# A change to a kernel

A Trainium2 kernel in raw Bass. Each change is traced through the code before it is run; then its result is given, and at the end why.

## The inputs

The reference program's inputs, by name, type and shape:

~~~text
x: float32 [8, 96, 128, 128]
L0_conv_f_w: float32 [96, 96]
L0_conv_f_b: float32 [96]
L0_conv_v_w: float32 [96, 96]
L0_conv_v_b: float32 [96]
L0_conv_proj_w: float32 [96, 96]
L0_conv_proj_b: float32 [96]
L0_conv_sim_alpha: float32 [1]
L0_conv_sim_beta: float32 [1]
L0_ffn_W1: float32 [384, 96]
L0_ffn_b1: float32 [384]
L0_ffn_W2: float32 [96, 384]
L0_ffn_b2: float32 [96]
L1_conv_ln_gamma: float32 [96]
L1_conv_ln_beta: float32 [96]
L1_conv_dw_w1: float32 [96, 1, 3, 3]
L1_conv_dw_b1: float32 [96]
L1_conv_dw_w2: float32 [96, 1, 1, 5]
L1_conv_dw_b2: float32 [96]
L1_conv_dw_w3: float32 [96, 1, 5, 1]
L1_conv_dw_b3: float32 [96]
L1_conv_pw_w: float32 [96, 96, 1, 1]
L1_ffn_W1: float32 [384, 96]
L1_ffn_b1: float32 [384]
L1_ffn_W2: float32 [96, 384]
L1_ffn_b2: float32 [96]
~~~

## The kernel

This version passes the check below. Parts that the changes do not touch are left out, as marked.

~~~python
from contextlib import ExitStack
import concourse.bass as bass
from concourse import mybir
F32 = mybir.dt.float32
F16 = mybir.dt.float16
BF16 = mybir.dt.bfloat16
FP8 = mybir.dt.float8e5
U16 = mybir.dt.uint16
U32 = mybir.dt.uint32
ALU = mybir.AluOpType
ACT = mybir.ActivationFunctionType
AX_X = mybir.AxisListType.X
P = 128
B, C, H, W = 8, 96, 128, 128
HEADS, HD = 4, 24
M = 4
# ... lines 17 to 19 left out
NT = TOK // P
NK = 8
TPC = NT // NK
CH = TOK // NK
CW = TPC * C
HID = 4 * C
NJ = HID // P
HM = HEADS * M
BIGN = C + HM
# ... lines 29 to 40 left out
K_ID, K_HEAD, K_HMASK, K_SEL = 0, P, P + C, P + C + HM
K_CEN = K_SEL + P
K_SIDE = K_CEN + C
# ... lines 44 to 50 stand in the diff
        self.passed = ctx.enter_context(nc.semaphore(prefix + "passed"))
        self.sem = {n: ctx.enter_context(nc.semaphore(prefix + n)) for n in per}
    def __getitem__(self, name):
        return self.sem[name]
    def at(self, name, unit, pos):
        return unit.n * self.per[name] + pos + 1
# ... lines 57 to 102 left out
def ln_stats(pool, ev, tag, st, rstd, var, expo, unit, half, eps, gain, std=None):
# ... lines 104 to 107 left out
    earlier = unit if half else unit - 1
    if begun(earlier):
        pool.wait_ge(done, ev.at(tag, earlier, 1 - half))
    pool.tensor_scalar(var[:], st[:, o:o + n, 2], gain / C, eps, ALU.mult, ALU.add).then_inc(step, 1)
# ... lines 112 to 115 left out
    else:
        m.then_inc(step, 1)
        pool.wait_ge(step, ev.at(tag + "_s", unit, per_half * half + 1))
        pool.tensor_tensor(std[:, o:o + n], var[:], rstd[:, o:o + n], ALU.mult).then_inc(done, 1)
# ... lines 120 to 124 left out
class FeedForward:
    def __init__(self, nc, ctx, phase, ev, ring, xT, wts, idb):
        self.nc, self.ev, self.ring, self.xT, self.w, self.idb = nc, ev, ring, xT, wts, idb
        sb = lambda n, s, d: ctx.enter_context(nc.sbuf_tensor(phase + n, s, d))
# ... lines 129 to 136 left out
        self.st = sb("st2", [P, NT, 3], F32)
# ... lines 138 to 140 left out
    def pool_norm(self, pool, i, pair):
        ev, x = self.ev, self.x_of(i)
        first = 2 * pair
        pool.wait_ge(ev["ln2"], ev.at("ln2", i, pair // 2))
        for k in (first, first + 1):
            if k >= 2:
                pool.wait_ge(ev["norm2"], ev.at("norm2", i, k - 2))
            elif begun(i - 1):
                pool.wait_ge(ev["norm2"], ev.at("norm2", i - 1, NK - 2 + k))
            t = slice(k * TPC, (k + 1) * TPC)
            pool.tensor_tensor(self.xc[:, k % 2], x[:, k * CW:(k + 1) * CW].rearrange("p (t c) -> p t c", c=C),
                               per_token(self.st[:, t, 1], TPC), ALU.subtract).then_inc(ev["cen2"], 1)
        for k in (first, first + 1):
            pool.wait_ge(ev["cen2"], ev.at("cen2", i, k))
            if begun(i - 1):
                pool.wait_ge(ev["q8_full"], ev.at("q8_full", i - 1, k))
            t = slice(k * TPC, (k + 1) * TPC)
            pool.tensor_tensor(self.q8[:, t, :], self.xc[:, k % 2], per_token(self.rstd[:, t], TPC), ALU.mult,
                               saturate=False).then_inc(ev["norm2"], 1)
    def dve_hidden(self, dve, i, k):
        ev, b = self.ev, k % 2
# ... lines 162 to 169 left out
    def dve_y(self, dve, i, k):
        ev = self.ev
        dve.wait_ge(ev["y16"], ev.at("y16", i, k))
        y = self.y16[:, k % 2, :].rearrange("p (t c) -> p t c", c=C)
        dve.tensor_tensor(self.y16b[:, k % 2, :].rearrange("p (t c) -> p t c", c=C), y,
                          self.w["b2"][:].unsqueeze(1).to_broadcast([P, TPC, C]), ALU.add).then_inc(ev["yb"], 1)
# ... lines 176 to 179 left out
        ev, ring = self.ev, self.ring
# ... lines 181 to 185 left out
        bank = ring.bank("q8", k)
# ... lines 187 to 191 left out
        ev = self.ev
# ... lines 193 to 202 left out
        ev, ring, b = self.ev, self.ring, k % 2
# ... lines 204 to 207 left out
        bank = ring.bank("y", k)
# ... lines 209 to 218 left out
        ev = self.ev
# ... lines 220 to 226 left out
        ev = self.ev
# ... lines 228 to 235 left out
        self.nc, self.ev, self.ring, self.xT, self.w, self.idb = nc, ev, ring, xT, wts, idb
        sb = lambda n, s, d: ctx.enter_context(nc.sbuf_tensor(phase + n, s, d))
# ... lines 238 to 245 left out
        self.st = sb("st2", [P, NT, 3], F32)
        self.rstd = sb("rstd2", [P, NT], F32)
    def pe_hidden(self, pe, i, k, j):
        ev, n = self.ev, NJ * k + j
# ... lines 250 to 258 left out
        ev, n = self.ev, NJ * k + j
# ... lines 260 to 267 left out
        ev, b = self.ev, k % 2
# ... lines 269 to 276 left out
FFN_EVENTS = dict(x1=NK, bn2=NK, ln2=2, ln2_s=2, cen2=NK, norm2=NK, q8_full=NK, y_full=NK, c_full=NK, q8c=NK, hidden=NK, h16=NK,
                  relu=NK, hq=NK, y16=NK, yb=NK, x2=NK, cout=NK)
def load_ffn_weights(nc, sb, sem, blk_name, w1, b1, w2, b2, b2_column=False):
# ... lines 280 to 298 left out
        for d, s in ((out["w1"], e1), (out["w2"], e2), (out["b1"], eb1), (out["b2"], eb2)):
            dve.tensor_copy(d[:], s[:]).then_inc(cast, 1)
        dve.wait_ge(cast, 8)
# ... lines 302 to 315 stand in the diff
        sb = lambda n, s, d: ctx.enter_context(nc.sbuf_tensor(n, s, d))
        sem = lambda n: ctx.enter_context(nc.semaphore(n))
        front_uses, back_uses = [], []
        for s in range(FFN_SLOTS):
            if s + 1 < NK:
                back_uses.append(("q8", s + 1, 0, "q8c", s + 1))
            back_uses += [("c", k, -1, "cout", k) for k in C_AT_BEFORE.get(s, ())]
# ... lines 323 to 335 stand in the diff
                front_uses.append(("simT", SIMT_AT[s], 2, "simT", SIMT_AT[s]))
            if s == AGG_AT:
                front_uses.append(("agg", 0, 2, "gathered", 0))
            front_uses += [(stage, 0, 3, event, 0) for slot, stage, event in
                           ((SIDE_AT, "side", "sided"), (STD_AT, "std", "stdT"), (MEAN_AT, "pool", "pooled"), (CF_AT, "cf", "cfc"),
                            (CN2_AT, "cn2", "cn2c"), (CW_AT, "cw", "cwc")) if s == slot]
        back_uses.append(("q8", 0, 1, "q8c", 0))
        NX, NB = 2, 5
        NSQ = 4
# ... lines 345 to 351 stand in the diff
        xq_ld = [sem(f"A_xq_loaded{p}") for p in range(NX)]
        x2_done = [[sem(f"A_x2_stored{h}{p}") for p in range(2)] for h in range(2)]
        std_ld = [sem(f"A_std_row{p}") for p in range(NX)]
# ... lines 355 to 358 left out
        cst = sb("A_cst", [P, K_W], F32)
        idb = sb("A_idb", [P, P], BF16)
        ident = cst[:, K_ID:K_ID + P]
        headones = cst[0:C, K_HEAD:K_HEAD + C]
        hmask = cst[0:C, K_HMASK:K_HMASK + HM]
        hmask_one = cst[0:C + 1, K_HMASK:K_HMASK + HM]
        sel = cst[0:2, K_SEL:K_SEL + P]
        centring = cst[0:C, K_CEN:K_CEN + C]
# ... lines 367 to 372 stand in the diff
        wf_x = sb("A_wf_x", [C, C + 1], F32)
        wp_ext = sb("A_wp_ext", [C + 1, C + 1], F32)
        bp_ext = sb("A_bp_ext", [2, C + 1], F32)
# ... lines 376 to 379 left out
        xT = [sb(f"A_xT{p}", [P, NK * CW], F32) for p in range(NB)]
# ... lines 381 to 385 left out
        pooled = [sb(f"A_pooled{p}", [C + 1, HM], F32) for p in range(2)]
        cf, csq, cn2, cpow, chat = (sb("A_" + n, [C, M], F32) for n in ("cf", "csq", "cn2", "cpow", "chat"))
        c16 = sb("A_c16", [C, HM], F32)
# ... lines 389 to 396 stand in the diff
        guard = sb("A_guard", [P, NT], F32)
        sim32 = sb("A_sim32", [P, NT, 32], F32)
        simr = sb("A_simr", [P, NT, 32], F32)
        simT = [sb(f"A_simT{p}", [P, NK, P], F32) for p in range(2)]
        weight = sb("A_weight", [P, 2], F32)
        gathered = sb("A_gathered", [P, C + 1], F32)
        summed = sb("A_summed", [C + 1, HM], F32)
        rden = sb("A_rden", [P, 1], F32)
        aT4 = sb("A_aT4", [C + 1, TPC, 32], F32)
        pabd = sb("A_pabd", [P, CW], F32)
        st1 = sb("A_st1", [P, NT, 3], F32)
# ... lines 408 to 418 left out
        front = Ring(front_uses, [ctx.enter_context(nc.psum_tensor(f"A_fbank{p}", [P, 512], F32)) for p in range(4)])
        back = Ring(back_uses, [ctx.enter_context(nc.psum_tensor(f"A_bbank{p}", [P, 512], F32)) for p in range(2)])
        s_wc, s_wfc = front.bank("side", 0)[0:C, 0:2 * C], front.bank("side", 0)[0:C, 2 * C:3 * C]
        s_side, s_pool = front.bank("side", 0)[:, 0:C], front.bank("pool", 0)[0:C, 0:M]
# ... lines 423 to 425 left out
        s_val, s_pa = front.bank("val", 0)[0:C + 1, 0:HM], front.bank("pa", 0)[:, 0:C + 1]
        ff = SplitFeedForward(nc, ctx, "A_", ev, back, xT, wts, idb)
# ... lines 428 to 434 left out
        def _(sp):
# ... lines 436 to 470 left out
            def store_x2(i, h):
# ... lines 472 to 474 left out
                sp.dma_start(x2_dram[i.n, :, h * w:(h + 1) * w],
                             xT[i.buf(NB)][:, h * w:(h + 1) * w]).then_inc(x2_done[h][i.buf(2)], 16)
            def body(i):
                p, q3 = i - 1, i + 3
# ... lines 479 to 482 left out
                if q3.real:
                    sp.wait_ge(ev["stdT"], ev.at("stdT", q3, 0))
                    sp.sem_inc(ev.passed, 1)
                    sp.dma_start(xq[q3.buf(NX)][C:C + 1, :], std_row[:]).then_inc(std_ld[q3.buf(NX)], 16)
# ... lines 487 to 504 left out
        def _(pe):
# ... lines 506 to 536 left out
            def turn_sim(i, h):
                q = i + 2
                pe.wait_ge(ev["sim"], ev.at("sim", q, h))
# ... lines 540 to 546 left out
            def gather(i):
                q = i + 2
                pe.wait_ge(ev["simr"], ev.at("simr", q, 1))
# ... lines 550 to 554 left out
                m.then_inc(ev["agg"], 1)
            def sum_rows(i):
                q = i + 1
                pe.wait_ge(ev["gathered"], ev.at("gathered", q, 1))
                bank_free(front, i, "sum", 0)
                pe.matmul(s_sum, gathered[:], sel_rows, start=True, stop=False)
                pe.matmul(s_sum, ident[0:C + 1, 0:C + 1], pooled[q.buf(2)][:], start=False, stop=True).then_inc(ev["sum"], 1)
            def values(i):
                q = i + 1
                pe.wait_ge(ev["summed"], ev.at("summed", q, 0))
                bank_free(front, i, "val", 0)
                pe.matmul(s_val, wv_ext[:], summed[:], start=True, stop=True).then_inc(ev["val"], 1)
            def project(i):
                q = i + 1
                pe.wait_ge(ev["aT4"], ev.at("aT4", q, 0))
                bank_free(front, i, "pa", 0)
                pe.matmul(s_pa, aT4[:].rearrange("c t m -> c (t m)"), wp_ext[:], start=True, stop=False)
                pe.matmul(s_pa, sel, bp_ext[:], start=False, stop=True).then_inc(ev["pa"], 1)
            def side_sums(i):
                q = i + 3
                pe.wait_ge(ev["rmask"], ev.at("rmask", q, 1))
                bank_free(front, i, "side", 0)
                for t in range(NT):
                    j = t % TPC
                    m = pe.matmul(s_side[32 * j:32 * j + 32, :], rmask[:, t, :], xT[q.buf(NB)][:, t * C:(t + 1) * C],
                                  start=(t < TPC), stop=(t >= NT - TPC))
                m.then_inc(ev["side"], 1)
# ... lines 582 to 586 left out
                pe.transpose(s_std, std1[q.buf(NB)][:], ident).then_inc(ev["std_full"], 1)
            def centre(i, stage, out, lhs, rhs, needs):
                q = i + 3
# ... lines 590 to 597 stand in the diff
                bank_free(front, i, "out", k)
                pe.matmul(front.bank("out", k)[:, 0:CW], simT[q.buf(2)][:, k, :], pabd[:],
                          start=True, stop=True).then_inc(ev["out_full"], 1)
# ... lines 601 to 603 left out
                for t in range(TPC):
                    m = pe.transpose(back.bank("c", k)[0:C, t * P:(t + 1) * P], xc3[:, k // 4, (k % 4) * TPC + t, :], ident)
                m.then_inc(ev["c_full"], 1)
# ... lines 607 to 614 stand in the diff
                        ff.pe_hidden(pe, i, s, 0)
                        ff.pe_hidden(pe, i, s, 1)
                    for k in C_AT_BEFORE.get(s, ()):
                        if p.real:
                            c_turn(i, p, k)
                    bigs = BIG_AT.get(s, ()) if q2.real else ()
# ... lines 621 to 624 left out
                    if i.real and s < NK:
                        ff.pe_hidden(pe, i, s, 2)
                    for c in bigs[1:]:
# ... lines 628 to 641 stand in the diff
                        turn_sim(i, SIMT_AT[s])
                    if q2.real and s == AGG_AT:
                        gather(i)
                    if q3.real and s == SIDE_AT:
                        side_sums(i)
                    if q3.real and s == STD_AT:
                        turn_std(i)
                    if q3.real and s == MEAN_AT:
                        centre(i, "pool", s_pool, sides[:], sel_quarters, "sided")
                    if q3.real and s == CF_AT:
                        centre(i, "cf", s_cf, big_w[:, 0:C], pooled[q3.buf(2)][:, 0:M], "pooled")
                    if q3.real and s == CN2_AT:
                        centre(i, "cn2", s_cn2, headones, csq[:], "csq")
                    if q3.real and s == CW_AT:
                        centre(i, "cw", s_cw, wf_x[:], c16[:], "c16")
                    for k in C_AT.get(s, ()):
                        if i.real:
                            c_turn(i, i, k)
                if q1.real:
                    ff.pe_q8(pe, i, q1, 0)
            steps(pe, body)
        @block.scalar
        def _(act):
            act.wait_ge(setup, 16 * n_loads)
            def fwd(q, k):
# ... lines 667 to 670 left out
                act.activation(xT[q.buf(NB)][:, k * CW:(k + 1) * CW], front.bank("fwd", k)[:, 0:CW],
                               ACT.Copy).then_inc(ev["xT"], 1)
# ... lines 673 to 681 left out
            def turned_sim(q, h):
                act.wait_ge(ev["simT_full"], ev.at("simT_full", q, h))
                if begun(q - 1):
                    act.wait_ge(ev["gathered"], ev.at("gathered", q - 1, 1))
                act.activation(simT[q.buf(2)][:, 4 * h:4 * h + 4, :],
                               front.bank("simT", h)[:, :].rearrange("p (k n) -> p k n", k=4),
                               ACT.Copy, accum_out=weight[:, h:h + 1]).then_inc(ev["simT"], 1)
            def norm3(u, k):
                if u.n == 0 and k == 0:
                    act.wait_ge(taps_st, 32)
                if k % 4 == 0:
                    act.wait_ge(ev["ln3"], ev.at("ln3", u, k // 4))
# ... lines 694 to 704 left out
            def body(i):
                q1, q2, q3, q4, p = i + 1, i + 2, i + 3, i + 4, i - 1
                for s in range(FFN_SLOTS):
# ... lines 708 to 735 left out
                    if q3.real and s == SIDE_AT:
                        act.wait_ge(ev["side"], ev.at("side", q3, 0))
                        act.activation(sides[:], s_side, ACT.Copy).then_inc(ev["sided"], 1)
                    if q3.real and s == STD_AT:
                        act.wait_ge(ev["std_full"], ev.at("std_full", q3, 0))
# ... lines 741 to 744 left out
                    if q2.real and s in COS_AT:
                        h = COS_AT[s]
                        t = slice(h * NT // 2, (h + 1) * NT // 2)
                        act.wait_ge(ev["cos"], ev.at("cos", q2, h))
# ... lines 749 to 757 left out
        def _(dve):
# ... lines 759 to 764 left out
            dve.memset(sim32[:, :, HM:HM + 1], 1.0).then_inc(setup_dve, 1)
# ... lines 766 to 773 left out
            def bn(u, k, src, dst, stats):
                dve.wait_ge(ev[src], ev.at(src, u, k))
                for t in range(0, TPC, 2):
                    m = pair_stats(dve, stats, xT[u.buf(NB)], k * TPC + t)
                m.then_inc(ev[dst], 1)
            def pooled_tokens(q):
                dve.wait_ge(ev["pool"], ev.at("pool", q, 0))
                dve.tensor_copy(pooled[q.buf(2)][0:C, :].rearrange("c (h m) -> c h m", m=M),
                                s_pool.unsqueeze(1).to_broadcast([C, HEADS, M])).then_inc(ev["pooled"], 1)
            def centre_features(q):
# ... lines 784 to 786 left out
                dve.tensor_tensor(csq[:], cf[:], cf[:], ALU.mult).then_inc(ev["csq"], 1)
            def norms(q, c):
                dve.wait_ge(ev["big"], ev.at("big", q, c))
                dve.tensor_reduce(n2[:, c * HM:(c + 1) * HM], sq[:, c % NSQ].rearrange("p t (h d) -> p (t h) d", d=HD),
                                  AX_X, ALU.add).then_inc(ev["n2"], 1)
                if c % 4 == 3:
                    h = c // 4
                    v = slice(h * 4 * HM, (h + 1) * 4 * HM)
# ... lines 795 to 797 left out
                    dve.tensor_scalar(seed[:, v].bitcast(U32), n2c[:, v].bitcast(U32), -0.5, SEED_BITS, ALU.mult,
                                      ALU.add).then_inc(ev["seed"], 1)
            def cosines(q, h):
                dve.wait_ge(ev["rn"], ev.at("rn", q, h))
                n = NT // 2
                t, u = slice(h * n, (h + 1) * n), slice(h * n * HEADS, (h + 1) * n * HEADS)
                g3 = rn[:, u].rearrange("p (t h) -> p t h", h=HEADS)
                dve.tensor_tensor(g3, g3, guard[:, t].unsqueeze(2).to_broadcast([P, n, HEADS]),
                                  ALU.min).then_inc(ev["guarded"], 1)
                dve.wait_ge(ev["guarded"], ev.at("guarded", q, h))
                d3 = dots[:, t, :].rearrange("p t (h m) -> p (t h) m", m=M)
                dve.tensor_tensor(d3, d3, rn[:, u].unsqueeze(2).to_broadcast([P, n * HEADS, M]),
                                  ALU.mult).then_inc(ev["cos"], 1)
            def similarity(q, h):
# ... lines 812 to 833 stand in the diff
                dve.wait_ge(ev["agg"], ev.at("agg", q, 0))
                dve.tensor_copy(gathered[:, 0:C], s_agg).then_inc(ev["gathered"], 1)
            def sum_out(q):
                dve.wait_ge(ev["sum"], ev.at("sum", q, 0))
                dve.tensor_copy(summed[:], s_sum).then_inc(ev["summed"], 1)
            def own_heads(q):
                dve.wait_ge(ev["val"], ev.at("val", q, 0))
                dve.tensor_tensor(aT4[:, :, 0:HM], s_val.unsqueeze(1).to_broadcast([C + 1, TPC, HM]),
                                  hmask_one.unsqueeze(1).to_broadcast([C + 1, TPC, HM]), ALU.mult).then_inc(ev["aT4"], 1)
            def projected(q):
# ... lines 844 to 853 stand in the diff
                dve.tensor_tensor(v, front.bank("out", k)[:, 0:CW], v, ALU.add).then_inc(ev["x1"], 1)
            def join_taps():
                w1 = raw_taps[:, 0:TAPS1 * 3].rearrange("c (b d) -> c d b", b=TAPS1)
# ... lines 857 to 861 left out
                for a in range(TAPS3):
                    dve.wait_ge(taps_made, 2 + a)
                    v = middle[:, :, a:a + TAPS1]
                    dve.scalar_tensor_tensor(v, w1, w3[:, a:a + 1], v, ALU.mult, ALU.add).then_inc(taps_made, 1)
# ... lines 866 to 868 left out
                for e in range(2):
                    n = 4 + TAPS3 + 2 * e
                    last2 = edges[:, 0, :, P - 2:P] if e == 0 else edges[:, 1, :, 0:2]
                    pair = lambda a: w3[:, a:a + 2].unsqueeze(1).to_broadcast([C, 3, 2])
                    one = lambda b: w1[:, :, b:b + 1].to_broadcast([C, 3, 2])
                    dve.tensor_tensor(tap_sums[:, e], one(1), pair(1 if e == 0 else 2), ALU.mult).then_inc(taps_made, 1)
                    dve.tensor_tensor(last2, one(0 if e == 0 else 2), pair(2 if e == 0 else 1),
                                      ALU.mult).then_inc(taps_made, 1)
# ... lines 877 to 879 left out
                        m.then_inc(taps_made, 1)
            def body(i):
                q1, q2, q3, q4, p = i + 1, i + 2, i + 3, i + 4, i - 1
# ... lines 883 to 894 stand in the diff
                    if i.real and s >= 1:
                        ff.dve_y(dve, i, s - 1)
# ... lines 897 to 917 stand in the diff
                        pooled_tokens(q3)
                    if q3.real and s == CF_AT:
                        centre_features(q3)
                    if q3.real and s == CN2_AT:
                        dve.wait_ge(ev["cn2"], ev.at("cn2", q3, 0))
                        dve.tensor_scalar(cn2[:], s_cn2, NORM_EPS2, None, ALU.max).then_inc(ev["cn2c"], 1)
                    if q3.real and s == CW_AT:
                        dve.wait_ge(ev["cw"], ev.at("cw", q3, 0))
# ... lines 926 to 928 left out
        def _(pool):
            pool.wait_ge(setup_dve, n_setup)
            def ln1(q, half):
                pool.wait_ge(ev["bn1"], ev.at("bn1", q, 4 * half + 3))
                ln_stats(pool, ev, "ln1", st1, rstd1[q.buf(NB)], var[0], expo, q, half, EPS_C, 1.0,
                         std=std1[q.buf(NB)])
            def ln2(q, half):
                pool.wait_ge(ev["bn2"], ev.at("bn2", q, 4 * half + 3))
                if begun(q - 1):
                    pool.wait_ge(ev["norm2"], ev.at("norm2", q - 1, 4 * half + 3))
                ln_stats(pool, ev, "ln2", ff.st, ff.rstd, var[1], expo, q, half, EPS_T, 1.0)
            def ln3(i, half):
                pool.wait_ge(ev["bn3"], ev.at("bn3", i, 4 * half + 3))
                if begun(i - 1):
                    pool.wait_ge(ev["norm3"], ev.at("norm3", i - 1, 4 * half + 3))
                earlier = i if half else i - 1
                if begun(earlier):
                    pool.wait_ge(ev["ln3"], ev.at("ln3", earlier, 1 - half))
                n = NT // 2
                w = slice(half * n, (half + 1) * n)
                pool.tensor_scalar(var[2][:], st3[:, w, 2], (1.0 + EPS_L1) / C, EPS_L1 * EPS_C, ALU.mult,
                                   ALU.add).then_inc(ev["ln3_s"], 1)
                pool.tensor_scalar(less3[:], st3[:, w, 1], -1.0, 0.0, ALU.mult, ALU.add).then_inc(ev["ln3_s"], 1)
                pool.wait_ge(ev["ln3_s"], ev.at("ln3_s", i, 3 * half + 1))
                pool.tensor_tensor(rstd3[:, w], var[2][:], expo[:, 0:n], ALU.pow).then_inc(ev["ln3_s"], 1)
                pool.wait_ge(ev["ln3_s"], ev.at("ln3_s", i, 3 * half + 2))
                pool.tensor_tensor(shift3[:, w], less3[:], rstd3[:, w], ALU.mult).then_inc(ev["ln3"], 1)
            def r_by_side(q, h):
                pool.wait_ge(ev["ln1"], ev.at("ln1", q, h))
                if begun(q - 1):
                    pool.wait_ge(ev["side"], ev.at("side", q - 1, 0))
                n = NT // 2
                w = slice(h * n, (h + 1) * n)
                pool.tensor_tensor(rmask[:, w, 2 * h:2 * h + 2], rstd1[q.buf(NB)][:, w].unsqueeze(2).to_broadcast([P, n, 2]),
                                   side.unsqueeze(1).to_broadcast([P, n, 2]), ALU.mult).then_inc(ev["rmask"], 1)
            def scaled_sim(q, h):
                pool.wait_ge(ev["sim"], ev.at("sim", q, h))
                n = NT // 2
                w = slice(h * n, (h + 1) * n)
                pool.tensor_tensor(simr[:, w, 0:HM], sim32[:, w, 0:HM],
                                   rstd1[q.buf(NB)][:, w].unsqueeze(2).to_broadcast([P, n, HM]), ALU.mult).then_inc(ev["simr"], 1)
            def centres(q):
                pool.wait_ge(ev["cn2c"], ev.at("cn2c", q, 0))
                pool.tensor_tensor(cpow[:], cn2[:], expo[0:C, 0:M], ALU.pow).then_inc(ev["cpow"], 1)
                pool.wait_ge(ev["cpow"], ev.at("cpow", q, 0))
                pool.tensor_tensor(chat[:], cf[:], cpow[:], ALU.mult).then_inc(ev["chat"], 1)
                pool.wait_ge(ev["chat"], ev.at("chat", q, 0))
                pool.tensor_tensor(c16[:].rearrange("c (h m) -> c h m", m=M),
                                   chat[:].unsqueeze(1).to_broadcast([C, HEADS, M]),
                                   hmask.rearrange("c (h m) -> c h m", m=M), ALU.mult).then_inc(ev["c16"], 1)
            def inverse_norms(q, h):
                v, w = slice(h * 4 * HM, (h + 1) * 4 * HM), slice(h * NT // 2, (h + 1) * NT // 2)
                steps_of = 11
                pool.wait_ge(ev["seed"], ev.at("seed", q, h))
                pool.tensor_scalar(guard[:, w], rstd1[q.buf(NB)][:, w], NORM_EPS2 ** -0.5, None, ALU.mult)
                n, a = n2c[:, v], newton[:, 2, :]
                ys = [seed[:, v], newton[:, 0, :], newton[:, 1, :], rn[:, v]]
                for t in range(3):
                    y, o = ys[t], steps_of * h + 4 * t
                    if t:
                        pool.wait_ge(ev["rn_s"], ev.at("rn_s", q, o - 1))
                    pool.tensor_tensor(a, y, y, ALU.mult).then_inc(ev["rn_s"], 1)
                    pool.wait_ge(ev["rn_s"], ev.at("rn_s", q, o))
                    pool.tensor_tensor(a, a, n, ALU.mult).then_inc(ev["rn_s"], 1)
                    pool.wait_ge(ev["rn_s"], ev.at("rn_s", q, o + 1))
                    pool.tensor_scalar(a, a, -0.5, 1.5, ALU.mult, ALU.add).then_inc(ev["rn_s"], 1)
                    pool.wait_ge(ev["rn_s"], ev.at("rn_s", q, o + 2))
# ... lines 996 to 1028 stand in the diff
                    r_by_side(q4, 0)
            steps(pool, body)
def phase_b(nc, valid, dwb, strip_dram, edge_dram, x3_dram, y3_dram, last):
    with ExitStack() as ctx:
        sb = lambda n, s, d: ctx.enter_context(nc.sbuf_tensor("B_" + n, s, d))
        ps = lambda n, s: ctx.enter_context(nc.psum_tensor("B_" + n, s, F32))
        HB = B // 2
        NB, NY = 5, 4
        PAD = TAPS2 // 2
        ev = Events(nc, ctx, "B_", dict(rows=2, mid=2, first=2, sums=2 * (TAPS2 - 1)))
# ... lines 1039 to 1140 left out
        def _(dve):
# ... lines 1142 to 1149 left out
            dve.tensor_tensor(row_bias[:], s_sums, coefs[:, :, 0], ALU.mult).then_inc(biases, 1)
            dve.tensor_tensor(col_bias[:], s_sums, coefs[:, :, 1], ALU.mult).then_inc(biases, 1)
            dve.wait_ge(biases, 2)
            dve.tensor_tensor(col_bias[:], col_bias[:], coefs[:, :, 2], ALU.add).then_inc(biases, 1)
            def tap(c, t, h):
# ... lines 1155 to 1159 left out
                dve.scalar_tensor_tensor(y, mid[c.buf(2)][:, half(h), t:t + W], coefs[:, c.n, 3 + t:4 + t], y,
                                         ALU.mult, ALU.add).then_inc(ev["sums"], 1)
# ... lines 1162 to 1168 left out
class RowFeedForward(SplitFeedForward):
    def __init__(self, nc, ctx, phase, ev, ring, xT, wts, idb):
        self.nc, self.ev, self.ring, self.xT, self.w, self.idb = nc, ev, ring, xT, wts, idb
        sb = lambda n, s, d: ctx.enter_context(nc.sbuf_tensor(phase + n, s, d))
# ... lines 1173 to 1179 left out
        self.st = sb("st2", [P, NT, 3], F32)
        self.rstd = sb("rstd2", [P, NT], F32)
        self.shift = sb("shift2", [P, NT], F32)
    def act_norm(self, act, i, k):
        ev = self.ev
        if k % 4 == 0:
            act.wait_ge(ev["ln2"], ev.at("ln2", i, k // 4))
# ... lines 1187 to 1193 left out
        ev, ring = self.ev, self.ring
# ... lines 1195 to 1199 left out
        bank = ring.bank("q8", k)
# ... lines 1201 to 1205 left out
        ev, ring, b = self.ev, self.ring, k % 2
# ... lines 1207 to 1210 left out
        bank = ring.bank("y", k)
# ... lines 1212 to 1216 left out
        ev = self.ev
# ... lines 1218 to 1224 left out
        ev = self.ev
# ... lines 1226 to 1228 left out
class LastBuffers:
    NB = 4
    EARLY = {64: "weights", 68: "x0", 72: "t0", 76: "x1", 80: "t1"}
    def __init__(self, nc, ctx, consts, pw_t, w1, b1, w2, b2, x2_dram, x3_dram):
        self.consts, self.pw_t, self.x2_dram, self.x3_dram = consts, pw_t, x2_dram, x3_dram
        sb = lambda n, s, d: ctx.enter_context(nc.sbuf_tensor(n, s, d))
# ... lines 1235 to 1242 left out
        self.cst = sb("C_cst", [P, P], F32)
# ... lines 1244 to 1248 left out
        self.xT = [sb(f"C_xT{p}", [P, NK, CW], F32) for p in range(self.NB)]
# ... lines 1250 to 1262 left out
        for side in range(2):
# ... lines 1264 to 1267 left out
    def sp_early(self, sp, c):
        what = self.EARLY.get(c)
        if what == "weights":
            sp.dma_start(self.cst[:], self.consts[:, 0:P]).then_inc(self.setup, 16)
# ... lines 1272 to 1275 left out
def phase_c(nc, bufs, y3_dram, out_dram):
    with ExitStack() as ctx:
        sb = lambda n, s, d: ctx.enter_context(nc.sbuf_tensor(n, s, d))
        sem = lambda n: ctx.enter_context(nc.semaphore(n))
        front_uses, back_uses = [], []
# ... lines 1281 to 1290 left out
        ev = Events(nc, ctx, "C_", dict(x1=NK, bn2=NK, ln2=2, ln2_s=6, norm2=NK, q8_full=NK, y_full=NK, c_full=NK, q8c=NK,
                                        hidden=NJ * NK, h16=NJ * NK, relu=NK, hq=NK, y16=NK, yb=NK, out=NK, pw_full=NK,
                                        turn_full=NK, gate=NK, out_st0=1, out_st1=1))
        NB, HR = LastBuffers.NB, RB // 2
# ... lines 1295 to 1297 left out
        cst, idb, pw, expo, var, less = bufs.cst, bufs.idb, bufs.pw, bufs.expo, bufs.var, bufs.less
        xT, x3q, y3q, gated, outq = bufs.xT, bufs.x3q, bufs.y3q, bufs.gated, bufs.outq
        xT_flat = [t[:].rearrange("p k w -> p (k w)") for t in xT]
        front = Ring(front_uses, [ctx.enter_context(nc.psum_tensor(f"C_fbank{p}", [P, 512], F32)) for p in range(2)])
        back = Ring(back_uses, [ctx.enter_context(nc.psum_tensor(f"C_bbank{p}", [P, 512], F32)) for p in range(4)])
        ff = RowFeedForward(nc, ctx, "C_", ev, back, xT_flat, wts, idb)
# ... lines 1304 to 1355 left out
        def _(pe):
# ... lines 1357 to 1381 left out
            def c_turn(i, k):
                pe.wait_ge(ev["x1"], ev.at("x1", i, k))
# ... lines 1384 to 1428 left out
        def _(dve):
            dve.wait_ge(setup, 32)
            dve.tensor_copy(idb[:], cst[:]).then_inc(setup_dve, 1)
            dve.memset(expo[:], -0.5).then_inc(setup_dve, 1)
            ffn_dve(dve)
            def gate(q, k):
# ... lines 1435 to 1441 left out
                dve.tensor_tensor(rows(gated[:, k % 2, :]), rows(front.bank("pw", k)[0:C, 0:CH])[:, ::-1, :],
                                  group(x3q[q.buf(2)], k), ALU.mult).then_inc(ev["gate"], 1)
            def x4(q, k):
# ... lines 1445 to 1448 left out
                dve.tensor_tensor(v, front.bank("turn", k)[:, 0:CW], v, ALU.add).then_inc(ev["x1"], 1)
            def stats(q, k):
                if k % 4 == 0 and begun(q - 1):
                    dve.wait_ge(ev["ln2"], ev.at("ln2", q - 1, k // 4))
                dve.wait_ge(ev["x1"], ev.at("x1", q, k))
                for t in range(0, TPC, 2):
                    m = pair_stats(dve, ff.st, ff.x_of(q), k * TPC + t)
                m.then_inc(ev["bn2"], 1)
            def out(i, k):
                if k % 4 == 0 and begun(i - 1):
                    n = f"out_st{k // 4}"
                    dve.wait_ge(ev[n], ev.at(n, i - 1, 0) * 16)
                dve.wait_ge(ev["c_full"], ev.at("c_full", i, k))
                dve.wait_ge(ev["yb"], ev.at("yb", i, k))
                dve.tensor_tensor(group(outq, k), rows(back.bank("c", k)[0:C, 0:CH]), rows(ff.y16b[:, k % 2, :]),
                                  ALU.add).then_inc(ev["out"], 1)
# ... lines 1465 to 1481 left out
        def _(pool):
            pool.wait_ge(setup_dve, 2)
            def norm_terms(q, half):
                n = NT // 2
                o = half * n
                pool.wait_ge(ev["bn2"], ev.at("bn2", q, 4 * half + 3))
# ... lines 1488 to 1492 left out
                if begun(earlier):
                    pool.wait_ge(ev["ln2"], ev.at("ln2", earlier, 1 - half))
                    pool.sem_inc(ev.passed, 1)
                pool.tensor_scalar(var[:], ff.st[:, o:o + n, 2], 1.0 / C, EPS_T, ALU.mult, ALU.add).then_inc(ev["ln2_s"], 1)
                pool.tensor_scalar(less[:], ff.st[:, o:o + n, 1], -1.0, 0.0, ALU.mult, ALU.add).then_inc(ev["ln2_s"], 1)
# ... lines 1498 to 1502 left out
                pool.tensor_tensor(ff.shift[:, o:o + n], less[:], ff.rstd[:, o:o + n], ALU.mult).then_inc(ev["ln2"], 1)
# ... lines 1504 to 1509 left out
def metaformer_kernel(nc, x, consts, wf_t, wf, bf, wv_t, bv, wp_t, bp, alpha, beta, w1_0, b1_0, w2_0, b2_0,
# ... lines 1511 to 1516 left out
    phase_a(nc, consts, x, wf_t, wf, bf, wv_t, bv, wp_t, bp, alpha, beta, w1_0, b1_0, w2_0, b2_0,
            gamma, beta_ln, dw13, strip_dram, edge_dram, x2_dram, x3_dram)
    with ExitStack() as ctx:
        bufs = LastBuffers(nc, ctx, consts, pw_t, w1_1, b1_1, w2_1, b2_1, x2_dram, x3_dram)
        phase_b(nc, valid, dwb, strip_dram, edge_dram, x3_dram, y3_dram, bufs)
        phase_c(nc, bufs, y3_dram, out)
def kernel(**inputs):
# ... lines 1524 to 1528 left out
    consts = np.zeros((P, K_W), np.float32)
    consts[:, K_ID:K_ID + P] = np.eye(P, dtype=np.float32)
    for h in range(HEADS):
        consts[h * HD:(h + 1) * HD, K_HEAD + h * HD:K_HEAD + (h + 1) * HD] = 1
        consts[h * HD:(h + 1) * HD, K_HMASK + h * M:K_HMASK + (h + 1) * M] = 1
    consts[0, K_SEL + HM:K_SEL + P:32] = 1
    for t in range(TPC):
        consts[1, K_SEL + 32 * t + HM:K_SEL + 32 * t + 32] = 1
    consts[C, K_HMASK:K_HMASK + HM] = 1
    consts[1, K_ROW + C] = 1
# ... lines 1539 to 1544 stand in the diff
    w3 = a["L1_conv_dw_w3"][:, 0, :, 0]
    dw13 = np.ascontiguousarray(np.concatenate([a["L1_conv_dw_w1"][:, 0].reshape(C, TAPS1 * 3), w3], axis=1))
    row = P - 1 - np.arange(P)[None, :] + np.arange(TAPS3)[:, None] - TAPS3 // 2
# ... lines 1548 to 1551 left out
    named = [
        ("x", a["x"]), ("consts", consts),
# ... lines 1554 to 1568 left out
~~~

## The check

Each version is built for the chip and then run in the instruction-level simulator with its race detector on. The run must end, and the outputs must be finite and agree with the reference within bounds. A version can fail by a data race, a semaphore race, a deadlock, NaN or inf, wrong values, a read of memory that it has not written, or a refusal by the build. The simulator fills memory that was never written with NaN and refuses most reads of bytes that still belong to an earlier tile.

## Change 1, to the kernel above

~~~diff
--- before.py
+++ after.py
@@ -44,7 +44,8 @@
 K_ROW = K_SIDE + 2
 K_ROWS = K_ROW + C + 1
 K_QUARTERS = K_ROWS + HM
-K_W = K_QUARTERS + M
+K_BLOCK = K_QUARTERS + M
+K_W = K_BLOCK + TPC
 class Events:
     def __init__(self, nc, ctx, prefix, per):
         self.per = per
@@ -302,14 +303,15 @@
     return out, sp_part, dve_part, cast
 BIG_AT = {0: (0, 1), 1: (2, 3), 2: (4, 5), 3: (6, 7)}
 FWD_AT = {6: (0, 1), 7: (2, 3, 4), 8: (5, 6, 7)}
-OUT_AT = {3: (0, 1), 4: (2, 3), 5: (4, 5), 6: (6, 7)}
+OUT_AT, OUT_LATE = {3: (0, 1), 4: (2, 3), 5: (4, 5)}, {0: (6, 7)}
+BN1_AT, BN1_LATE = {7: (0, 1), 8: (2, 3, 4)}, {0: (5, 6, 7)}
 C_AT_BEFORE = {0: (2, 3), 4: (4, 5), 5: (6, 7)}
 C_AT = {8: (0, 1)}
 COS_AT = {3: 0, 5: 1}
 SIM_AT = {4: 0, 6: 1}
-SIMT_AT = {5: 0, 7: 1}
-SIDE_AT, STD_AT, MEAN_AT, CF_AT, CN2_AT, CW_AT = 2, 2, 3, 4, 5, 8
-AGG_AT, SUM_AT, VAL_AT, PA_AT = 8, 0, 1, 2
+SIMT_AT = {6: 0, 8: 1}
+SIDE_AT, STD_AT, MEAN_AT, CF_AT, CN2_AT, CW_AT = 3, 3, 4, 5, 6, 8
+AGG_AT, GATHER_AT, SUM_AT, VAL_AT, HEADS_AT, PA_AT = 8, 0, 0, 1, 2, 2
 NORM3_AT, NORM3_LATE = {7: (0, 1), 8: (2, 3)}, {2: (4, 5), 3: (6, 7)}
 def phase_a(nc, consts, x, wf_t, wf, bf, wv_t, bv, wp_t, bp, alpha, beta, w1, b1, w2, b2, gamma, beta_ln, dw13, strip_dram, edge_dram, x2_dram, x3_dram):
     with ExitStack() as ctx:
@@ -323,13 +325,14 @@
             if s >= 1:
                 back_uses.append(("y", s - 1, 0, "y16", s - 1))
             back_uses += [("c", k, 0, "cout", k) for k in C_AT.get(s, ())]
-            if s == VAL_AT:
-                front_uses.append(("val", 0, 1, "aT4", 0))
             front_uses += [("big", c, 2, "big", c) for c in BIG_AT.get(s, ())]
+            front_uses += [("out", k, 0, "x1", k) for k in OUT_LATE.get(s, ())]
             front_uses += [("out", k, 1, "x1", k) for k in OUT_AT.get(s, ())]
             front_uses += [("fwd", k, 4, "xT", k) for k in FWD_AT.get(s, ())]
             if s == SUM_AT:
                 front_uses.append(("sum", 0, 1, "summed", 0))
+            if s == VAL_AT:
+                front_uses.append(("val", 0, 1, "aT4", 0))
             if s == PA_AT:
                 front_uses.append(("pa", 0, 1, "pabd", 0))
             if s in SIMT_AT:
@@ -345,7 +348,7 @@
         ev = Events(nc, ctx, "A_", dict(FFN_EVENTS, hidden=NJ * NK, h16=NJ * NK,
                     xT=NK, bn1=NK, ln1=2, ln1_s=4, pooled=1, cf=1, cfc=1, csq=1, cn2=1, cn2c=1, cpow=1, chat=1,
                     c16=1, cw=1, cwc=1, big=NK, n2=NK, n2c=2, seed=2, rn_s=22, rn=2, guarded=2, cos=2, sig=2, mx=2, eq=2,
-                    tie=6, only=2, sim=2, simr=2, simT=2, side=1, sided=1, pool=1, agg=1, gathered=2, sum=1, summed=1, val=1,
+                    tie=2 * (M - 2), only=2, sim=2, simr=2, simT=2, side=1, sided=1, pool=1, agg=1, gathered=2, sum=1, summed=1, val=1,
                     rden=1, aT4=1, pa=1, pabd=1, bn3=NK,
                     ln3=2, ln3_s=6, norm3=NK, fwd_full=NK, big_full=NK, simT_full=2, out_full=NK,
                     std_full=1, stdT=1, rmask=2, x3_st0=1, x3_st1=1))
@@ -367,6 +370,7 @@
         side = cst[:, K_SIDE:K_SIDE + 2]
         sel_rows = cst[:, K_ROWS:K_ROWS + HM]
         sel_quarters = cst[:, K_QUARTERS:K_QUARTERS + M]
+        own_block = cst[:, K_BLOCK:K_BLOCK + TPC]
         w_raw = sb("A_w_raw", [C, 2 * C], F32)
         big_w = sb("A_big_w", [C + 1, BIGN], F32)
         wv_ext = sb("A_wv_ext", [C + 1, C + 1], F32)
@@ -389,8 +393,7 @@
         sq = sb("A_sq", [P, NSQ, TPC, C], F32)
         dots = sb("A_dots", [P, NT, HM], F32)
         sim = sb("A_sim", [P, NT, HM], F32)
-        eq = sb("A_eq", [P, NT * HEADS, M], F32)
-        taken = sb("A_taken", [P, NT * HEADS, M - 1], F32)
+        eq = sb("A_eq", [P, NT * HEADS, M * (M - 2) + 1], F32)
         n2, n2c, rn, mx = (sb("A_" + n, [P, NT * HEADS], F32) for n in ("n2", "n2c", "rn", "mx"))
         seed = sb("A_seed", [P, NT * HEADS], F32)
         newton = sb("A_newton", [P, 3, NT // 2 * HEADS], F32)
@@ -590,8 +593,7 @@
                 pe.wait_ge(ev[needs], ev.at(needs, q, 0))
                 bank_free(front, i, stage, 0)
                 pe.matmul(out, lhs, rhs, start=True, stop=True).then_inc(ev[stage], 1)
-            def out(i, k):
-                q = i + 1
+            def out(i, q, k):
                 if k == 0:
                     pe.wait_ge(ev["pabd"], ev.at("pabd", q, 0))
                     pe.wait_ge(ev["simT"], ev.at("simT", q, 1))
@@ -607,8 +609,6 @@
             def body(i):
                 q1, q2, q3, q4, p = i + 1, i + 2, i + 3, i + 4, i - 1
                 for s in range(FFN_SLOTS):
-                    if q1.real and s == VAL_AT:
-                        values(i)
                     if i.real and s + 1 < NK:
                         ff.pe_q8(pe, i, i, s + 1)
                     if i.real and s < NK:
@@ -628,14 +628,19 @@
                         big(i, c)
                     if i.real and s >= 1 and bigs:
                         ff.pe_y(pe, i, s - 1)
+                    for k in OUT_LATE.get(s, ()):
+                        if i.real:
+                            out(i, i, k)
                     for k in OUT_AT.get(s, ()):
                         if q1.real:
-                            out(i, k)
+                            out(i, q1, k)
                     for k in FWD_AT.get(s, ()):
                         if q4.real:
                             fwd(i, k)
                     if q1.real and s == SUM_AT:
                         sum_rows(i)
+                    if q1.real and s == VAL_AT:
+                        values(i)
                     if q1.real and s == PA_AT:
                         project(i)
                     if q2.real and s in SIMT_AT:
@@ -812,22 +817,23 @@
                 n = NT // 2
                 t, u = slice(h * n, (h + 1) * n), slice(h * n * HEADS, (h + 1) * n * HEADS)
                 s3 = sim[:, t, :].rearrange("p t (h m) -> p (t h) m", m=M)
-                e = eq[:, u, :]
+                e = eq[:, u, 0:M]
                 dve.wait_ge(ev["sig"], ev.at("sig", q, h))
                 dve.tensor_reduce(mx[:, u], s3, AX_X, ALU.max).then_inc(ev["mx"], 1)
                 dve.wait_ge(ev["mx"], ev.at("mx", q, h))
                 dve.tensor_tensor(e, s3, mx[:, u].unsqueeze(2).to_broadcast([P, n * HEADS, M]),
                                   ALU.is_equal).then_inc(ev["eq"], 1)
                 dve.wait_ge(ev["eq"], ev.at("eq", q, h))
-                dve.tensor_copy(taken[:, u, 0], e[:, :, 0]).then_inc(ev["tie"], 1)
                 for m in range(1, M - 1):
-                    dve.wait_ge(ev["tie"], ev.at("tie", q, (M - 1) * h + m - 1))
-                    dve.tensor_tensor(taken[:, u, m], taken[:, u, m - 1], e[:, :, m], ALU.max).then_inc(ev["tie"], 1)
-                dve.wait_ge(ev["tie"], ev.at("tie", q, (M - 1) * h + M - 2))
-                dve.tensor_tensor(e[:, :, 1:M], e[:, :, 1:M], taken[:, u, :], ALU.is_gt).then_inc(ev["only"], 1)
+                    if m > 1:
+                        dve.wait_ge(ev["tie"], ev.at("tie", q, (M - 2) * h + m - 2))
+                    dve.tensor_tensor(eq[:, u, M * m], eq[:, u, M * (m - 1)], e[:, :, m], ALU.max).then_inc(ev["tie"], 1)
+                dve.wait_ge(ev["tie"], ev.at("tie", q, (M - 2) * h + M - 3))
+                dve.tensor_tensor(e[:, :, 1:M], e[:, :, 1:M], eq[:, u, 0:M * (M - 2) + 1:M], ALU.is_gt).then_inc(ev["only"], 1)
                 dve.wait_ge(ev["only"], ev.at("only", q, h))
-                dve.tensor_tensor(sim32[:, t, 0:HM], sim[:, t, :], e.rearrange("p (t h) m -> p t (h m)", h=HEADS),
-                                  ALU.mult).then_inc(ev["sim"], 1)
+                dve.tensor_tensor(sim32[:, t, 0:HM].rearrange("p t (h m) -> p t h m", m=M),
+                                  sim[:, t, :].rearrange("p t (h m) -> p t h m", m=M),
+                                  e.rearrange("p (t h) m -> p t h m", h=HEADS), ALU.mult).then_inc(ev["sim"], 1)
             def gather_out(q):
                 dve.wait_ge(ev["simT"], ev.at("simT", q, 1))
                 dve.tensor_tensor(gathered[:, C:C + 1], weight[:, 0:1], weight[:, 1:2], ALU.add).then_inc(ev["gathered"], 1)
@@ -844,10 +850,10 @@
                 dve.wait_ge(ev["pa"], ev.at("pa", q, 0))
                 dve.reciprocal(rden[:], s_pa[:, C:C + 1]).then_inc(ev["rden"], 1)
                 dve.wait_ge(ev["rden"], ev.at("rden", q, 0))
-                for t in range(TPC):
-                    g = slice(32 * t, 32 * t + 32)
-                    m = dve.tensor_scalar(pabd[g, t * C:(t + 1) * C], s_pa[g, 0:C], rden[g, :], None, ALU.mult)
-                m.then_inc(ev["pabd"], 1)
+                dve.scalar_tensor_tensor(pabd[:].rearrange("p (t c) -> p t c", c=C),
+                                         s_pa[:, 0:C].unsqueeze(1).to_broadcast([P, TPC, C]), rden[:],
+                                         own_block.unsqueeze(2).to_broadcast([P, TPC, C]),
+                                         ALU.mult, ALU.mult).then_inc(ev["pabd"], 1)
             def x1(q, k):
                 dve.wait_ge(ev["out_full"], ev.at("out_full", q, k))
                 v = xT[q.buf(NB)][:, k * CW:(k + 1) * CW]
@@ -883,12 +889,14 @@
                 if i.n == -3:
                     join_taps()
                 for s in range(FFN_SLOTS):
-                    if q1.real and s == VAL_AT:
+                    if q1.real and s == HEADS_AT:
                         own_heads(q1)
                     if q2.real and s in COS_AT:
                         cosines(q2, COS_AT[s])
                     if i.real and s < NK:
                         ff.dve_hidden(dve, i, s)
+                    if q1.real and s == GATHER_AT:
+                        gather_out(q1)
                     for c in BIG_AT.get(s, ()):
                         if q2.real:
                             norms(q2, c)
@@ -897,21 +905,28 @@
                         if (s - 1) % 4 == 0 and begun(i - 1):
                             dve.wait_ge(ev["ln3"], ev.at("ln3", i - 1, (s - 1) // 4))
                         bn(i, s - 1, "x2", "bn3", st3)
+                    for k in OUT_LATE.get(s, ()):
+                        if i.real:
+                            x1(i, k)
                     for k in OUT_AT.get(s, ()):
                         if q1.real:
                             x1(q1, k)
-                    for k in FWD_AT.get(s, ()):
-                        if q4.real:
-                            bn(q4, k, "xT", "bn1", st1)
+                    if q2.real and s in SIM_AT:
+                        similarity(q2, SIM_AT[s])
+                    for k in OUT_LATE.get(s, ()):
+                        if i.real:
+                            bn(i, k, "x1", "bn2", ff.st)
                     for k in OUT_AT.get(s, ()):
                         if q1.real:
                             bn(q1, k, "x1", "bn2", ff.st)
+                    for k in BN1_AT.get(s, ()):
+                        if q4.real:
+                            bn(q4, k, "xT", "bn1", st1)
+                    for k in BN1_LATE.get(s, ()):
+                        if q3.real:
+                            bn(q3, k, "xT", "bn1", st1)
                     if q1.real and s == PA_AT:
                         projected(q1)
-                    if q2.real and s in SIM_AT:
-                        similarity(q2, SIM_AT[s])
-                    if q2.real and s == AGG_AT:
-                        gather_out(q2)
                     if q1.real and s == SUM_AT:
                         sum_out(q1)
                     if q3.real and s == MEAN_AT:
@@ -996,33 +1011,34 @@
                     pool.tensor_tensor(ys[t + 1], y, a, ALU.mult).then_inc(ev["rn_s"] if t < 2 else ev["rn"], 1)
             def body(i):
                 q1, q2, q3, q4, p = i + 1, i + 2, i + 3, i + 4, i - 1
+                if p.real:
+                    ln3(p, 1)
+                if i.real:
+                    ln2(i, 1)
+                    ff.pool_norm(pool, i, 2)
                 if q3.real:
                     ln1(q3, 1)
                     r_by_side(q3, 1)
+                if q2.real:
+                    inverse_norms(q2, 0)
+                    pool.wait_ge(ev["rn"], ev.at("rn", q2, 0))
                 if i.real:
-                    ff.pool_norm(pool, i, 2)
-                if p.real:
-                    ln3(p, 1)
-                for h in range(2):
-                    if q2.real:
-                        inverse_norms(q2, h)
-                        pool.wait_ge(ev["rn"], ev.at("rn", q2, h))
-                    if i.real and h == 0:
-                        ff.pool_norm(pool, i, 3)
+                    ff.pool_norm(pool, i, 3)
+                if q2.real:
+                    inverse_norms(q2, 1)
+                    pool.wait_ge(ev["rn"], ev.at("rn", q2, 1))
                 if i.real:
                     ln3(i, 0)
                 if q2.real:
                     scaled_sim(q2, 0)
                 if q1.real:
                     ln2(q1, 0)
+                    ff.pool_norm(pool, q1, 0)
                 if q3.real:
                     centres(q3)
-                if q1.real:
-                    ff.pool_norm(pool, q1, 0)
                 if q2.real:
                     scaled_sim(q2, 1)
                 if q1.real:
-                    ln2(q1, 1)
                     ff.pool_norm(pool, q1, 1)
                 if q4.real:
                     ln1(q4, 0)
@@ -1539,6 +1555,8 @@
     for t in range(TPC):
         consts[32 * t:32 * t + HM, K_ROWS:K_ROWS + HM] = np.eye(HM, dtype=np.float32)
         consts[32 * t:32 * t + M, K_QUARTERS:K_QUARTERS + M] = np.eye(M, dtype=np.float32) / np.float32(2 * CH)
+    for t in range(TPC):
+        consts[32 * t:32 * t + 32, K_BLOCK + t] = 1
     consts[0:C, K_CEN:K_CEN + C] = np.eye(C, dtype=np.float32) - np.float32(1 / C)
     consts[:, K_SIDE] = np.arange(P) % QS < QS // 2
     consts[:, K_SIDE + 1] = np.arange(P) % QS >= QS // 2
~~~

### Trace

1. Hunks in order.
- Constants: `K_BLOCK` adds `TPC` columns; `K_W` grows.
- Schedule tables: `OUT_AT` loses k=6,7 to `OUT_LATE` at slot 0 of the next body; `BN1_AT`/`BN1_LATE` split the bn1 statistics; `SIMT_AT`, the side chain, `GATHER_AT` and `HEADS_AT` move.
- `front_uses`: "out" 6,7 enter slot 0 ahead of "sum"; "val" moves behind "big" 2,3 in slot 1.
- Events: `tie` becomes 2*(M-2) = 4.
- Buffers: `eq` widens to 9 columns, `taken` goes, `own_block` is a view of `cst`.
- PE: `out(i, q, k)`, late outs, `values` moved.
- DVE: `similarity`, `projected`, and the order in `body`.
- Pool: the order in `body`; `ln2(q1, 1)` becomes `ln2(i, 1)` one body later.
- Host: ones in `K_BLOCK`.

2. `similarity`. Is the tie chain still right? `e = eq[:, u, 0:M]` holds columns 0..3. m=1 writes column 4 from columns 0 and 1. m=2 waits `tie` at 2h+0, then writes column 8 from columns 4 and 2. The last wait is position 2h+1, the second increment of the half. `0:M * (M - 2) + 1:M` is 0:9:4, columns 0, 4, 8: three prefix maxima against `e[:, :, 1:M]`. All three columns are written first, and there is no overlap with the output. The final product uses matching [P, t, h, m] shapes. This closes.

3. Space. `eq` plus `taken` was 512*(4+3)*4 = 14336 bytes; the new `eq` is 512*9*4 = 18432 bytes. Growth is 4096 bytes plus 16 for `cst`. The full total cannot be formed from the printed lines.

4. `projected`. `scalar_tensor_tensor` has one PSUM tensor, `s_pa`, one SBUF tensor, `own_block`, and a [P,1] SBUF scalar `rden`. One PSUM input is allowed by the Trainium skill's PSUM page, and the two SBUF inputs both start at partition 0. `K_BLOCK + t` is 1 on partitions 32t..32t+31, so the same diagonal blocks are kept and the rest becomes zero. `rden` was already needed on every partition. `wait_ge(ev["rden"], ...)` stands before it.

5. `pabd` lifetime. `out(i, i, 6)` and `out(i, i, 7)` read it in slot 0; `projected(q1)` rewrites it in slot 2. DVE has by then waited in `x1(i, 6)` and `x1(i, 7)` on `out_full`. Closed. `simT[i.buf(2)]` is rewritten for unit i+2 at slot 6, after `simT_full`, which PE signals after the late outs; matmuls complete in program order. Closed.

6. Pool order: can it hang? `ln2(i, 1)` needs `bn2` position 7 of unit i, which DVE gives in slot 0 after `x1(i, 7)`. Those need PE's slot-0 outs. PE before them needs `pe_q8(i, i, 1)`, thus `norm2` k=1, made by `pool_norm(q1, 1)` at the end of the previous body. `ln3(p, 1)` needs `bn3` position 7, given in slot 8 of the previous body. `ln1(q3, 1)` needs `bn1` 5..7 of q3, given in slot 0 by `BN1_LATE`. No cycle appears in these printed lines.

7. `st1` reuse. `bn(q4, 4)` at slot 8 writes half 1, which `ln1(q3, 1)` read. DVE's `pooled_tokens(q3)` at slot 4 waits on `pool`, behind `sided`, `side`, `rmask` and `ln1`. Ordered. In `ff.st`, `bn(q1, 4)` at slot 5 follows unit i's `norm2` for k=4 through hidden work at slots up to 5. No fault follows.

8. Front ring: which banks do the late outs meet? Uses per body: 8 big, 8 out, 8 fwd, sum, val, pa, 2 simT, agg, and six of the side chain: 36, a multiple of 4. With rotation over `p in range(4)`, the bank is index % 4. (The `Ring` class lines are left out; its rotation and the tuple's meaning, stage, k, unit offset, release event, position, are taken from the calls.) The end of the list, slot 8: fwd 5,6,7 at 30,31,32; simT 1 at 33; agg at 34; cw at 35. Slot 0 begins: big 0 at 0, big 1 at 1, out 6 at 2, out 7 at 3, sum at 4. So agg (34 % 4 = 2) and the next body's out 6 share bank 2.

9. What releases the agg bank? `front_uses.append(("agg", 0, 2, "gathered", 0))`: position 0 of `gathered`, which has two per unit. In `gather_out` the first increment comes from `gathered[:, C:C + 1], weight[:, 0:1], weight[:, 1:2]`, which does not touch PSUM. The second comes from `dve.tensor_copy(gathered[:, 0:C], s_agg)`, the read of the bank. For unit 1, position 0 waits for 1*2+0+1 = 3, while the copy raises the count to 4.

10. How did the old order hold? Old slot 0 was big 0, big 1, sum, so sum was at index 2 and next in agg's bank. `sum_rows` itself does `pe.wait_ge(ev["gathered"], ev.at("gathered", q, 1))`, position 1, before its matmul. The early release did no harm there. The change puts out 6 in that place, and `out` with k=6 skips the `k == 0` waits. Its printed guard is only `bank_free(front, i, "out", k)`.

11. Does another wait cover it? Middle trip, i=1: agg was written in body 0 for unit 2, and DVE's `gather_out(q1)` for unit 2 now runs in body 1 slot 0. Position 0 is 2*2+0+1 = 5; the copy raises 6. PE before out 6 does q8 1, hidden 0, c 2 and 3 of p, and big 0 and 1. Bank 0's release is an ACT `xT`, bank 1's is ACT's `simT`. DVE's slot-0 work ahead of `gather_out` is `dve_hidden(i, 0)`; nothing printed makes PE wait for a DVE result behind the copy. After count 5, PE may run `front.bank("out", k)[:, 0:CW]` with `start=True` over `s_agg` while DVE copies it. Engine queues are independent, and the Trainium skill's PSUM page states that a TensorE write and a VectorE read on the same bank and quadrant together raise `PSUM_COLLISION`.

12. Remaining places. `val` is behind `sum` in both the ring and PE; `own_heads` at slot 2 precedes `projected`. `sum_out` follows `x1(i, 7)` on DVE, matching PE's order of outs, then sum. These close.

13. Weighing. Steps 2 to 7 and 12 give no fault. Step 11 gives an unordered PE write and DVE read of bank 2 in every full body, by dependency rather than luck of timing, provided the ring rotates as step 8 takes it. The forecast is a data race on the PSUM bank shared by `agg` and out 6.

Verdict before the run: it fails with a data race (chance of passing: 8 in 100).

### Result

The version failed with a data race.

~~~text
PsumBankConflict: PSUM bank conflict (core 0): PE WRITE(A_fbank2) and the earlier DVE READ(A_fbank2) both use PSUM bank 2, partitions 0-31, and nothing orders them: the earlier instruction is DVE instruction #199 and engine PE is only synchronized with DVE instructions through #198.
Prior Instruction I-23149 : DVE TensorCopy wait:S[A_agg]>=2 out=[dt.float32@A_gathered_set:[[97, 128], [1, 96]]] in=[dt.float32@A_fbank2_set:[[512, 128], [1, 96]]]  update:S[A_gathered]++1
Current Instruction I-1202 :  PE Matmult wait:S[A_gathered]>=3 out=[dt.float32@A_fbank2_set:[[512, 128], [1, 384]]] in=[dt.float32@A_pabd_set:[[384, 128], [1, 384]], dt.float32@A_simT0_set+768:[[1024, 128], [1, 128]]] start_tensor_calc=True stop_tensor_calc=True tile_size=(128, 128) tile_position=(0, 0)  update:S[A_out_full]++1
~~~

## Trying a fix

Steps 8 to 11 found this fault: `out` 6 is the PE write to `A_fbank2`, its `S[A_gathered]>=3` is position 0, and DVE #199 is the copy that raises the count to 4. The ring entry must name position 1, the increment of `s_agg`'s reader.

~~~diff
--- before.py
+++ after.py
@@ -339,5 +339,5 @@
                 front_uses.append(("simT", SIMT_AT[s], 2, "simT", SIMT_AT[s]))
             if s == AGG_AT:
-                front_uses.append(("agg", 0, 2, "gathered", 0))
+                front_uses.append(("agg", 0, 2, "gathered", 1))
             front_uses += [(stage, 0, 3, event, 0) for slot, stage, event in
                            ((SIDE_AT, "side", "sided"), (STD_AT, "std", "stdT"), (MEAN_AT, "pool", "pooled"), (CF_AT, "cf", "cfc"),
~~~

The guard of `out` 6 becomes a wait for 4, so the copy out of `s_agg` is counted. No cycle should follow: `gather_out(q1)` stands ahead of the late `x1` on DVE, and its `simT` and `agg` waits rest on PE work of the previous body. No space is added. The main risk is a second fault in the rearranged Pool and DVE order that the first conflict hid. Chance of passing: 82 in 100.

The patched version passed the check.

The pass confirms that waiting for position 1 closes the reported conflict; the patched version was not run on a chip. The patch cures the fault: `out` 6 now waits for the read of `s_agg`. It gives up only the overlap of that matmul with the copy, which was the fault itself, and keeps the new slots. The hunks for `similarity` and `projected` passed with the rest, but no run tested them alone.

## Why change 1 failed

The rule is the PSUM page's in the Trainium skill: a TensorE write and a VectorE read of one bank and quadrant must be ordered, since the chip does not arbitrate. Before the change `sum_rows`, the bank's next user, supplied that order by its own wait. A chip could be harmed here, by a collision or by `start=True` overwriting `s_agg` before the copy (not run).

The trace in hindsight. Steps 8 to 11 decided it. Step 8 assumed the ring's rotation and the meaning of its entries, those lines being left out, and the patch rests on the same reading; the bank and the `S[A_gathered]>=3` in the message agree with it.

Step 3 is false: "512*(4+3)*4 = 14336 bytes". `NT * HEADS` is 32*4 = 128 (TPC 4, NK 8), so 3584 bytes become 4608, a growth of 1024 plus 16.

Step 6 is false: "`norm2` k=1, made by `pool_norm(q1, 1)`". Pair 0 makes k=0 and 1, so it is `pool_norm(q1, 0)`; its conclusion stands.

The trace named no second fault, and the patched version passed.

To carry over. When a change reorders a bank ring, check for each new neighbour pair that the new user is ordered after the last read of the bank, by the position of the release event or by another wait, since the former next user may have carried the missing wait itself.
